# A change to a kernel

A Trainium2 kernel in raw Bass. Each change is traced through the code before it is run; then its result is given, and at the end why.

## The inputs

From the reference program:

~~~python
kernel_name = 'mk_sandwich_d1_jaxref_r2_0fa37c'
~~~

The reference program's inputs, by name, type and shape:

~~~text
L0_attn_x: float32 [1, 8192, 512]
L0_attn_in_proj_w: float32 [512, 1024]
L0_attn_in_proj_b: float32 [1024]
L0_attn_conv_w: float32 [512, 1, 3]
L0_attn_conv_b: float32 [512]
L0_attn_logit_a: float32 [512]
L0_attn_ssm_b: float32 [512]
L0_attn_ssm_c: float32 [512]
L0_attn_ssm_d: float32 [512]
L0_attn_out_proj_w: float32 [512, 512]
L0_attn_out_proj_b: float32 [512]
L0_attn_ln_w: float32 [512]
L0_attn_ln_b: float32 [512]
L0_ffn_W1: float32 [2048, 512]
L0_ffn_b1: float32 [2048]
L0_ffn_W2: float32 [512, 2048]
L0_ffn_b2: float32 [512]
~~~

## The kernel

This version passes the check below. Parts that the changes do not touch are left out, as marked.

~~~python
from contextlib import ExitStack
import concourse.bass as bass
from concourse import mybir
P = 128
D = 512
TT = 512
NB = TT // P
KC = D // P
LAG = 4
X_SLOTS = 4
G_SLOTS = 5
H_SLOTS = 6
T_SLOTS = 4
EPS = 1e-5
ACT_SCALE = 2048.0
F32 = mybir.dt.float32
F32R = mybir.dt.float32r
F16 = mybir.dt.float16
# ... lines 19 to 40 left out
FINAL = ((0, 2), (2, 3), (3, 4))
AT_V = (8.9, 8.95, 16.3, 17.2)
W1_CHUNK, W2_CHUNK = "w1", "w2"
ORDER = ([(W1_CHUNK, i) for i in range(8)] + [(W2_CHUNK, i) for i in range(4)] + [(W1_CHUNK, i) for i in range(8, 12)]
# ... lines 45 to 52 stand in the diff
        work()
def spread(at, step, works):
    return [(at + step * i, w) for i, w in enumerate(works)]
def build(nc, x, w_in, w_out, w1t, w2t, params, rows, out):
    T = x.shape[0]
    NT = T // TT
    FF = w1t.shape[1]
    FC = FF // P
# ... lines 61 to 66 left out
    w_out_d = w_out.rearrange("(k p) n -> p k n", p=P)
# ... lines 68 to 71 left out
    place = {chunk: o for o, chunk in enumerate(ORDER)}
    with ExitStack() as ctx:
        def sb(name, shape, dt=F32):
            return ctx.enter_context(nc.sbuf_tensor(name, shape, dt))
        def sem(name):
            return ctx.enter_context(nc.semaphore(name))
        win_hi = sb("win_hi", [P, KC, 2 * D], F16)
        win_lo = sb("win_lo", [P, KC, 2 * D], F16)
        wo_hi = sb("wo_hi", [P, KC, D], F32R)
        wo_lo = sb("wo_lo", [P, KC, D], F32R)
        w1 = sb("w1", [P, KC, FF], F8)
        w2 = sb("w2", [P, FC, D], F8)
# ... lines 84 to 89 stand in the diff
        tp = sb("tp", [P, T_SLOTS, 2, D], F16)
        hb = sb("hb", [P, NB, D])
        x1T = sb("x1T", [P, 2, 2 * KC, TT], F16)
        x3T = sb("x3T", [P, 2 * KC, TT], F16)
# ... lines 94 to 97 left out
        g_hi = sb("g_hi", [P, KC, TT], F32R)
# ... lines 99 to 104 left out
        wo_raw = x3T[:, :, :].rearrange("p k t -> p (k t)").bitcast(F32).rearrange("p (k n) -> p k n", k=KC)
# ... lines 106 to 112 left out
        rsc = sb("rsc", [P, 3, NB])
        c0 = sb("c0", [P, 4, NB])
        rs4 = sb("rs4", [P, NB])
        nm4 = sb("nm4", [P, NB])
        mhalf = sb("mhalf", [P, NB])
        carry = sb("carry", [P, KC])
        tmp4 = sb("tmp4", [P, 3, NB])
        ones = sb("ones", [P, P])
        wmax = sb("wmax", [P, 8])
        wrow = sb("wrow", [P, 4])
        sig = sb("sig", [P, 1])
# ... lines 124 to 134 left out
        f1b = [ctx.enter_context(nc.psum_tensor(f"f1b{i}", [P, 512], F32)) for i in range(2)]
        f2b = [ctx.enter_context(nc.psum_tensor(f"f2b{i}", [P, 512], F32)) for i in range(NB)]
        x_in = [sem(f"x_in{i}") for i in range(X_SLOTS)]
        x0_in = [sem(f"x0_in{j}") for j in range(NB)]
        par_in, wout_in, row_in = sem("par_in"), sem("wout_in"), sem("row_in")
# ... lines 140 to 145 left out
        const_ok, prep, pmx, pm1 = sem("const_ok"), sem("prep"), sem("pmx"), sem("pm1")
        win_h, win_l, wo_h, wo_l = sem("win_h"), sem("win_l"), sem("wo_h"), sem("wo_l")
        abs_ok = [sem("abs_ok_act"), sem("abs_ok_dve")]
        thr_ok, thr_mm, sign_ok, w_ok = sem("thr_ok"), sem("thr_mm"), sem("sign_ok"), sem("w_ok")
        par_ok, tanh_ok, b1_mm = sem("par_ok"), sem("tanh_ok"), sem("b1_mm")
        bn_ok = [sem(f"bn_ok{i}") for i in range(5)]
        mv_ok = [sem(f"mv_ok{i}") for i in range(5)]
        ve_ok, pool_ok = sem("ve_ok"), sem("pool_ok")
        rs_ok = [sem(f"rs_ok{i}") for i in range(5)]
        half_ok = [sem(f"half_ok{i}") for i in range(4)]
        xn_ok, x1_hi, x1_lo, v_mm, v_ok = sem("xn_ok"), sem("x1_hi"), sem("x1_lo"), sem("v_mm"), sem("v_ok")
        transposed = [sem(f"transposed{i}") for i in range(T_SLOTS)]
        left_ok, right_ok, edge_ok = sem("left_ok"), sem("right_ok"), sem("edge_ok")
# ... lines 159 to 164 stand in the diff
        f2_sum, fin_last, xc_ok = sem("f2_sum"), sem("fin_last"), sem("xc_ok")
        f1_mm, gelu_ok, hh_ok, hl_ok, f2_mm, f_ok, fn_ok, fin_ok = (
            sem("f1_mm"), sem("gelu_ok"), sem("hh_ok"), sem("hl_ok"), sem("f2_mm"), sem("f_ok"),
            sem("fn_ok"), sem("fin_ok"))
# ... lines 169 to 176 left out
        misc_no = {g: i for i, g in enumerate(groups)}
        reader = {"u": g_ok, "v": v_ok, "o": h_ok}
        blocks = [(kind, t, j) for kind, t in (("t1", 0), ("t1", 1), ("t1", 2), ("t3", 0)) for j in range(NB)]
        for s in STEPS:
            _, c, n, _ = tiles(s)
# ... lines 182 to 189 stand in the diff
        def bank(kind, t, i):
            if (kind, t) == ("v", 0):
                return f2b[i]
            if (kind, t) in (("v", 1), ("o", 0)):
                return (f1b + f2b[:2])[i]
            if (kind, t) in (("u", 0), ("v", 2)):
                return (misc + f2b[2:])[i]
# ... lines 197 to 202 stand in the diff
            return xs[:, NT % X_SLOTS] if c == NT - 1 else hb
        def xn_of(t, j):
            return (hb, yb, yb)[t][:, j, :] if t < 3 else xn[:, :]
        def mean_var(ln):
            return mv[:, ln, :, :]
# ... lines 208 to 215 left out
        def chunk_raw(o):
# ... lines 217 to 219 left out
            if o < N_RING:
                return xs[:, X_SLOTS - 1, o % RAW_SLOTS, :]
            return ring[:, 12 - (o - N_RING) % 2, :]
        def wait_chunk(eng, o):
            if N_KEPT <= o < N_RING:
                eng.wait_ge(ring_in[o % RAW_SLOTS], 16)
            if o >= N_RING:
                eng.wait_ge(pair_in[(o - N_RING) % 2], 16 * ((o - N_RING) // 2 + 1))
        def signs(o):
            return o // 4 + 1 if o < N_KEPT else N_KEPT // 4 + o - N_KEPT + 1
        block = ctx.enter_context(nc.Block())
        @block.sync
        def _(sp):
            def load_x(t):
                if t >= X_SLOTS:
                    sp.wait_ge(fin_ok, NB * (t - X_SLOTS + 1))
                if t == X_SLOTS - 2:
                    sp.wait_ge(win_l, 2 * KC)
                if t == X_SLOTS - 1:
                    sp.wait_ge(w_ok, N_RING)
                sp.dma_start(xs[:, t % X_SLOTS, :, :], x_d[t]).then_inc(x_in[t % X_SLOTS], 16)
            def load_w1(q):
                if q == 2:
                    sp.wait_ge(win_l, 2 * KC)
                sp.dma_start(w1_raw[q], w1_d[q]).then_inc(w1_in[q], 16)
# ... lines 245 to 252 left out
            def reload(o):
                if o < N_RING:
                    sp.wait_ge(w_ok, o - RAW_SLOTS + 1)
                    done = ring_in[o % RAW_SLOTS]
                else:
                    if o == N_RING + 1:
                        sp.wait_ge(w_ok, place[W2_CHUNK, 3] + 1)
                    elif o > N_RING + 1:
                        sp.wait_ge(w_ok, o - 1)
                    done = pair_in[(o - N_RING) % 2]
                sp.dma_start(chunk_raw(o), chunk_src(o)).then_inc(done, 16)
            def store(t, j):
                if t < NT - 1:
                    sp.wait_ge(fin_ok, NB * t + j + 1)
                else:
                    sp.wait_ge(fin_last, j + 1)
                sp.dma_start(out_d[t, j], hb[:, j, :]).then_inc(out_st[j], 16)
            def transpose(kind, t, j):
                if kind == "t1":
                    dst, split = x1T[:, t % 2], x1_lo
                    if t > 1 and j == 0:
# ... lines 274 to 282 stand in the diff
                r = block_no[kind, t, j] % T_SLOTS
                sp.wait_ge(split, NB * t + j + 1)
                sp.dma_start_transpose(dst[:, :, j * P:(j + 1) * P],
                                       tp[:, r].rearrange("p h d -> p (h d)")).then_inc(transposed[r], 16)
            def transposes(kind, t):
                for j in range(NB):
                    transpose(kind, t, j)
            sp.dma_start(par[:, :], params).then_inc(par_in, 16)
            for j in range(NB):
                sp.dma_start(xs[:, 0, j, :], x_d[0, :, j, :]).then_inc(x0_in[j], 16)
# ... lines 293 to 313 stand in the diff
            reload(N_RING + 2)
            transposes("t1", 3)
            for o in range(N_RING + 3, NCH):
                reload(o)
            transposes("t3", 1)
# ... lines 319 to 334 left out
        def _(pe):
# ... lines 336 to 353 left out
            def in_proj(kind, t, b, done):
                if b == 0:
                    wait_tile(pe, "t1", t)
# ... lines 357 to 362 left out
                for k in range(KC):
# ... lines 364 to 368 left out
                    mm = pe.matmul(o[:, :], wl, x1T[:, s_, k, :], start=False, stop=k == KC - 1)
                mm.then_inc(done, 1)
            def o(c, j):
                out_ = take("o", c, j)
                js = slice(j * P, (j + 1) * P)
                for k in range(KC):
                    pe.wait_ge(glo_ok, KC * c + k + 1)
                    pe.matmul(out_[:, :], g_hi[:, k, js], wo_hi[:, k, :], start=k == 0, stop=False)
                    pe.matmul(out_[:, :], g_hi[:, k, js], wo_lo[:, k, :], start=False, stop=False)
                    mm = pe.matmul(out_[:, :], g_lo[:, k, js], wo_hi[:, k, :], start=False, stop=k == KC - 1)
# ... lines 379 to 391 stand in the diff
                            mm.then_inc(o_mm, 1)
            def f1(t, j):
                i = FC * t + j
                if t == 0:
# ... lines 396 to 403 stand in the diff
                for k in range(KC):
                    w = w1[:, k, j * P:(j + 1) * P]
                    pe.matmul(b[:, :], w, src[:, k, :], start=k == 0, stop=False)
                    mm = pe.matmul(b[:, :], w, src[:, KC + k, :], start=False, stop=k == KC - 1)
                mm.then_inc(f1_mm, 1)
            def f2_last():
                for q in range(NB):
                    for j in range(FC - LAG, FC):
                        if q == 0:
                            pe.wait_ge(hl_ok, FC * (NT - 1) + j + 1)
                        i, qs = FC * (NT - 1) + j, slice(q * P, (q + 1) * P)
                        pe.matmul(f2b[q][:, :], h_hi[:, i % H_SLOTS, qs], w2[:, j, :], start=False, stop=False)
                        mm = pe.matmul(f2b[q][:, :], h_lo[:, i % H_SLOTS, qs], w2[:, j, :], start=False, stop=j == FC - 1)
                    mm.then_inc(f2_sum, 1)
            def f2(t, j):
# ... lines 419 to 428 left out
                for q in range(NB):
                    qs = slice(q * P, (q + 1) * P)
                    pe.matmul(f2b[q][:, :], h_hi[:, i % H_SLOTS, qs], w2[:, j, :], start=j == 0, stop=False)
                    mm = pe.matmul(f2b[q][:, :], h_lo[:, i % H_SLOTS, qs], w2[:, j, :], start=False, stop=j == FC - 1)
                mm.then_inc(f2_mm, 1)
            def warm(n):
                for _ in range(n):
                    pe.matmul(f1b[1][:, 0:P], ones[:, :], ones[:, :], start=True, stop=True)
            def setup_in_proj():
                pe.wait_ge(x1_hi, 2)
                warm(6)
                pe.wait_ge(pmx, KC + 1)
                pe.transpose(f2b[0][0:1, 0:P], wmax[:, 5:6], ident[:, :]).then_inc(pm1, 1)
                warm(4)
                pe.wait_ge(pmx, KC + 2)
                pe.matmul(f2b[1][:, 0:1], ones[0:1, :], wrow[0:1, 0:1], start=True, stop=True).then_inc(pm1, 1)
# ... lines 445 to 450 stand in the diff
                pe.matmul(thr_bank(m), ones[:, :], thr_s[:, m:m + 1], start=True, stop=True).then_inc(thr_mm, 1)
            def ffn_scale():
# ... lines 453 to 458 stand in the diff
                in_proj("v", 0, b, v_mm)
            in_proj("u", 0, 0, u_mm)
# ... lines 461 to 468 stand in the diff
                in_proj("v", 2, b, v_mm)
# ... lines 470 to 478 stand in the diff
                    for j in range(half(s)):
                        f1(fa, j)
# ... lines 481 to 486 stand in the diff
                for f in left:
                    f()
                if c is not None and s < NT:
# ... lines 490 to 501 left out
                left = [lambda j=j: f2(fa, j) for j in range(FC - LAG, FC)] if fa is not None else []
                if fa == NT - 1:
                    left = [f2_last]
# ... lines 505 to 512 left out
        def _(ve_):
            chain = [0]
            def link(ins):
                ins.then_inc(prep, 1)
                chain[0] += 1
                ve_.wait_ge(prep, chain[0])
            def stats(ln, t, j, src):
                if t > 0:
                    ve_.wait_ge(mv_ok[ln], NB * (t - 1) + j + 1)
                ve_.bn_stats(raw_stats(ln)[:, j, :], src).then_inc(bn_ok[ln], 1)
            def aggr(ln, t, j):
                ve_.wait_ge(bn_ok[ln], NB * t + j + 1)
                if t > 0:
                    ve_.wait_ge(rs_ok[ln], t)
                ve_.bn_aggr(mean_var(ln)[:, j, :], raw_stats(ln)[:, j, :]).then_inc(mv_ok[ln], 1)
# ... lines 528 to 535 stand in the diff
            def f_add(e, j):
                if e == NT - 1:
                    ve_.wait_ge(f2_sum, j + 1)
                elif j == 0:
                    ve_.wait_ge(f2_mm, FC * (e + 1))
                if e + 1 < NT - 1:
                    ve_.wait_ge(x3_lo, NB * (e + 1) + j + 1)
                else:
                    ve_.wait_ge(out_st[j], 16 * e)
                ve_.scalar_tensor_tensor(out=hb[:, j, :], in0=f2b[j][:, :], scalar=f_inv[:, 0:1], in1=b2_row,
                                         op0=ALU.mult, op1=ALU.add).then_inc(f_ok, 1)
# ... lines 547 to 553 left out
            def x_stats(n, j):
                if n == 0:
                    ve_.wait_ge(x0_in[j], 16)
                elif j == 0:
                    ve_.wait_ge(x_in[n % X_SLOTS], 16 * (n // X_SLOTS + (1 if n % X_SLOTS else 0)))
                stats(0, n, j, xs[:, n % X_SLOTS, j, :])
# ... lines 560 to 564 left out
            def taps(c, b, first):
                i = KC * c + b
                if first:
# ... lines 568 to 572 left out
                    src, w, done = v[:, c % 2, b, 0:TT], par[:, CW + b:CW + b + 1], tap0
                else:
# ... lines 575 to 579 left out
                    src, w, done = v[:, c % 2, b, 2:TT + 2], par[:, CW + 8 + b:CW + 9 + b], tap2
                dst = vl[:, b, :]
# ... lines 582 to 593 left out
            def y(c, b):
# ... lines 595 to 597 left out
                dst = yb[:, b, :]
# ... lines 599 to 607 left out
            def gate(c, b):
                i = KC * c + b
                ve_.wait_ge(sy_ok, i + 1)
                ve_.wait_ge(u_mm, i + 1)
                dst = yb[:, b, :]
                ve_.scalar_tensor_tensor(out=dst, in0=bank("u", c, b)[:, :], scalar=bu_sig[:, b:b + 1], in1=dst,
                                         op0=ALU.add, op1=ALU.mult).then_inc(g_ok, 1)
            def gate_lo(c, b):
                ve_.wait_ge(ghi_ok, KC * c + b + 1)
                ve_.tensor_tensor(g_lo[:, b, :], yb[:, b, :], g_hi[:, b, :].bitcast(F32),
                                  ALU.subtract).then_inc(glo_ok, 1)
            def t_lo(kind, t, j):
                src, ok, done = (xn_of(t, j), x1_hi, x1_lo) if kind == "t1" else (hb_of(t)[:, j, :], x3_hi, x3_lo)
                r = block_no[kind, t, j] % T_SLOTS
                ve_.wait_ge(ok, NB * t + j + 1)
                ve_.scalar_tensor_tensor(out=tp[:, r, 1, :], in0=src, scalar=ACT_SCALE, in1=tp[:, r, 0, :],
# ... lines 624 to 630 stand in the diff
            def h_stats(c, j):
                ve_.wait_ge(h_ok, NB * c + j + 1)
                stats(1, c, j, hb_of(c)[:, j, :])
            def norms(c):
                h, xsl = hb_of(c), xs[:, c % X_SLOTS]
                def wait_rstd(ln, j):
                    if c == 0 and j == 0:
                        ve_.wait_ge(half_ok[ln], 1)
                    elif j == (2 if c == 0 else 0):
                        ve_.wait_ge(rs_ok[ln], c + 1)
# ... lines 641 to 664 left out
            def less_shift(j):
                t = NT - 1
                xsj = xs[:, t % X_SLOTS, j, :]
                ve_.wait_ge(rs_ok[2], NT)
                ve_.tensor_scalar(xsj, xsj, c0[:, t % 4, j:j + 1], None, ALU.subtract).then_inc(xc_ok, 1)
            def setup_in_proj():
# ... lines 671 to 673 left out
                                      apply_absolute_value=True).then_inc(pmx, 1)
                ve_.wait_ge(pmx, KC)
                link(ve_.tensor_reduce(wmax[:, 4:5], wmax[:, 0:KC], AX.X, ALU.max))
# ... lines 677 to 685 stand in the diff
                ve_.wait_ge(pmx, KC + 3)
                link(ve_.reciprocal(wmax[:, 7:8], wmax[:, 6:7]))
            def setup_scales():
                link(ve_.tensor_scalar(inv_sig[:, :], wmax[:, 6:7], 1.0 / ACT_SCALE, None, ALU.mult))
                link(ve_.tensor_scalar(sig[:, :], wmax[:, 7:8], ACT_SCALE, None, ALU.mult))
                ve_.tensor_scalar(bu_sig[:, :], par[:, BIN:BIN + KC], sig[:, 0:1], None, ALU.mult).then_inc(par_ok, 1)
            def setup_split(i):
                k, hs = i % KC, (D if i < KC else 0)
                ve_.wait_ge(win_h, i + 1)
                ve_.scalar_tensor_tensor(out=win_lo[:, k, hs:hs + D], in0=wf[:, k, hs:hs + D],
                                         scalar=wmax[:, 7:8], in1=win_hi[:, k, hs:hs + D],
                                         op0=ALU.mult, op1=ALU.subtract).then_inc(win_l, 1)
# ... lines 698 to 722 left out
            def threshold(m):
                ve_.wait_ge(thr_mm, m + 1)
                link(ve_.tensor_scalar(thr[:, m:m + 1], thr_bank(m), 1.0 / (D * FF), 1e-8, ALU.mult, ALU.max))
                ve_.tensor_scalar(thr[:, m:m + 1], thr[:, m:m + 1], 0.5, None, ALU.mult).then_inc(thr_ok, 1)
                ve_.wait_ge(thr_ok, 2 * m + 2)
            def abs_sum(q):
                ve_.wait_ge(w1_in[q], 16)
                ve_.tensor_reduce(asum[:, q:q + 1], w1_raw[q].rearrange("p k n -> p (k n)"), AX.X, ALU.add,
                                  apply_absolute_value=True).then_inc(abs_ok[1], 1)
            def ternary(o):
                m = 0 if ORDER[o][0] == W1_CHUNK else 1
                wait_chunk(ve_, o)
                ve_.wait_ge(sign_ok, signs(o))
                ve_.scalar_tensor_tensor(out=chunk_dst(o), in0=chunk_raw(o), scalar=thr[:, m:m + 1],
                                         in1=chunk_dst(o), op0=ALU.is_gt, op1=ALU.min,
                                         saturate=False).then_inc(w_ok, 1)
# ... lines 739 to 749 stand in the diff
            for k in range(KC):
                setup_split(KC + k)
            setup_scales()
            setup_out_proj(0)
            t_lo("t1", 1, 0)
            setup_out_proj(1)
            t_lo("t1", 1, 1)
# ... lines 757 to 769 left out
            y(0, 0)
            taps(0, 1, False)
            threshold_sum(0)
# ... lines 773 to 778 stand in the diff
            taps(0, 3, False)
            y(0, 2)
# ... lines 781 to 795 stand in the diff
            def first_norm(kind, js):
                for j in js:
                    first[NB * kind + j][1]()
            pairs = range(0, 2), range(2, 4)
            for js in pairs:
                for j in js:
                    h_add(0, j)
                    h_stats(0, j)
                for j in js:
                    aggr(1, 0, j)
            for js in pairs:
                for kind in (A1, A2, B_STATS, B_AGGR):
                    first_norm(kind, js)
            threshold_sum(1)
# ... lines 810 to 821 stand in the diff
                items = []
                if e is not None and e != NT - 3:
                    items += epilogue(e)
                if s == NT:
                    items += norms(c) + [(at, lambda j=j: t_lo("t3", c, j)) for j, at in enumerate(AT_T3_LO_LAST)]
# ... lines 827 to 911 left out
            for j in range(NB):
                ve_.wait_ge(fn_ok, NB * e + j + 1)
                ve_.tensor_tensor(hb[:, j, :], hb[:, j, :], xs[:, e % X_SLOTS, j, :], ALU.add).then_inc(fin_last, 1)
        @block.scalar
        def _(act):
# ... lines 917 to 924 stand in the diff
                               bias=par[:, B1 + j:B1 + j + 1], scale=1.0 / ACT_SCALE).then_inc(gelu_ok, 1)
# ... lines 926 to 931 stand in the diff
                               scale=f_sc[:, 0:1]).then_inc(hh_ok, 1)
            def ffn(t, js):
                return (spread(js[0], 1, [lambda j=j: gelu(t, j) for j in js])
                        + spread(js[0] + 1.1, 1, [lambda j=j: hi(t, j) for j in js]))
            def ffn_norm(e, j):
                if j == 0:
                    act.wait_ge(rs_ok[4], e + 1)
                act.activation(hb[:, j, :], hb[:, j, :], ACT.Identity, bias=nm4[:, j:j + 1],
                               scale=rs4[:, j:j + 1]).then_inc(fn_ok, 1)
            def centre_tap(c, b):
# ... lines 942 to 946 left out
                act.activation(vl[:, b, :], v[:, c % 2, b, 1:TT + 1], ACT.Identity,
                               bias=par[:, CB + b:CB + b + 1], scale=par[:, CW + 4 + b:CW + 5 + b]).then_inc(tap1, 1)
            def d_conv(c, b):
# ... lines 950 to 955 left out
                act.activation(yb[:, b, :], vl[:, b, :], ACT.Copy,
                               scale=par[:, SD + b:SD + b + 1]).then_inc(dv_ok, 1)
            def residual(c, j):
# ... lines 959 to 964 left out
                act.activation(hb_of(c)[:, j, :], xs[:, c % X_SLOTS, j, :], ACT.Identity, bias=nm1[:, c % 4, j:j + 1],
                               scale=rs1[:, c % 4, j:j + 1]).then_inc(res_ok, 1)
# ... lines 967 to 969 left out
            def gate_hi(c, b):
                act.wait_ge(g_ok, KC * c + b + 1)
                if b == 0 and c > 0:
                    act.wait_ge(o_mm, NB * c)
                act.activation(g_hi[:, b, :], yb[:, b, :], ACT.Copy).then_inc(ghi_ok, 1)
            def norm_x(n, j):
                i = NB * n + j
                if j == 0:
                    act.wait_ge(rs_ok[0], n + 1)
                if n == 2:
# ... lines 980 to 985 stand in the diff
                src, ok, done = (xn_of(t, j), xn_ok, x1_hi) if kind == "t1" else (hb_of(t)[:, j, :], n3_ok, x3_hi)
                m = block_no[kind, t, j]
                act.wait_ge(ok, NB * t + j + 1)
# ... lines 989 to 994 stand in the diff
            def silu_v(n, b):
                act.wait_ge(v_mm, KC * n + b + 1)
                if n == 0 and b == 0:
                    act.wait_ge(prep, 3)
# ... lines 999 to 1004 left out
                act.activation(v[:, n % 2, b, 1:TT + 1], bank("v", n, b)[:, :], ACT.Silu,
                               bias=par[:, BIN + KC + b:BIN + KC + b + 1], scale=inv_sig[:, 0:1]).then_inc(v_ok, 1)
# ... lines 1007 to 1016 left out
            def sign_w1(q):
                sign_block(w1[:, :, q * 512:(q + 1) * 512], w1_raw[q], w1_in[q], 0)
# ... lines 1019 to 1023 left out
            def split_in(i):
                k, hs = i % KC, (D if i < KC else 0)
                act.wait_ge(prep, 2)
                act.activation(win_hi[:, k, hs:hs + D], wf[:, k, hs:hs + D], ACT.Copy,
                               scale=wmax[:, 7:8]).then_inc(win_h, 1)
            def split_out(k):
                act.wait_ge(wout_in, 16)
# ... lines 1031 to 1036 stand in the diff
                split_in(i)
            for k in range(KC):
# ... lines 1039 to 1044 stand in the diff
            abs_sum(0, 3, w1_raw[3], w1_in[3])
            silu_v(1, 0)
            d_conv(0, 0)
            silu_v(1, 1)
# ... lines 1049 to 1054 left out
            silu_y(0, 1)
            gate_hi(0, 0)
            d_conv(0, 3)
            silu_y(0, 2)
# ... lines 1059 to 1067 stand in the diff
            for b in range(KC):
# ... lines 1069 to 1080 stand in the diff
            for s in STEPS:
                fa, c, n, e = tiles(s)
                items = []
                if e is not None:
                    items += [(at, lambda j=j: ffn_norm(e, j)) for j, at in enumerate(AT_F_NORM)]
                if c is not None and s < NT:
                    items += [(at, lambda b=b: d_conv(c, b)) for b, at in enumerate(AT_D_CONV)]
# ... lines 1088 to 1141 left out
        def _(pool):
            chain = [0]
            def link(ins):
                ins.then_inc(pool_ok, 1)
                chain[0] += 1
                pool.wait_ge(pool_ok, chain[0])
            def rstd(ln, t, dst, last, js=slice(0, NB), done=None):
                pool.wait_ge(mv_ok[ln], NB * t + js.stop)
                link(pool.tensor_scalar(ve[:, ln, js], mean_var(ln)[:, js, 1], EPS, None, ALU.add))
                ins = pool.tensor_tensor(dst, ve[:, ln, js], mhalf[:, js], ALU.pow)
                if last:
                    ins.then_inc(done or rs_ok[ln], 1)
                else:
                    link(ins)
# ... lines 1156 to 1167 left out
            def rstd_f(e):
# ... lines 1169 to 1173 left out
                pool.tensor_scalar(nm4[:, :], tmp4[:, 2, :], -1.0, None, ALU.mult).then_inc(rs_ok[4], 1)
            def rstd_last(js):
                pool.wait_ge(fn_ok, NB * (NT - 1))
                rstd(4, NT - 1, rs4[:, js], False, js)
                link(pool.tensor_tensor(tmp4[:, 1, js], mean_var(4)[:, js, 0], rs4[:, js], ALU.mult))
                pool.tensor_scalar(nm4[:, js], tmp4[:, 1, js], -1.0, None, ALU.mult).then_inc(rs_ok[4], 1)
            def finish(e, j):
                pool.wait_ge(fn_ok, NB * e + j + 1)
                pool.tensor_tensor(hb[:, j, :], hb[:, j, :], xs[:, e % X_SLOTS, j, :], ALU.add).then_inc(fin_ok, 1)
            def keep_state(c, b):
                i = KC * c + b
# ... lines 1185 to 1194 stand in the diff
                if n < NT:
                    pool.wait_ge(v_ok, KC * (n + 1))
                if n < NT:
                    pool.wait_ge(tap2, KC * (n - 1))
# ... lines 1199 to 1206 left out
            pool.memset(ident[:, :], 0.0).then_inc(const_ok, 1)
            pool.memset(ones[:, :], 1.0).then_inc(const_ok, 1)
            pool.wait_ge(const_ok, 2)
            pool.affine_select(out=ident[:, :], in_=ident[:, :], compare_op=ALU.not_equal, fill=1.0, base=0,
                               pattern=[[-1, P]], channel_multiplier=1).then_inc(const_ok, 1)
            link(pool.memset(mhalf[:, :], -0.5))
# ... lines 1213 to 1221 stand in the diff
            keep_state(0, 0)
            first_edge(2)
            keep_state(0, 1)
# ... lines 1225 to 1227 left out
            keep_state(0, 3)
            halves = slice(0, 2), slice(2, NB)
            for i, js in enumerate(halves):
# ... lines 1231 to 1238 stand in the diff
                items = []
                if s == NT - 1:
                    edges(NT)
                if e is not None:
                    rstd_f(e)
                if s == NT:
                    rstd(1, c, rsc[:, 0, :], True)
# ... lines 1246 to 1293 left out
~~~

## The check

Each version is built for the chip and then run in the instruction-level simulator with its race detector on. The run must end, and the outputs must be finite and agree with the reference within bounds. A version can fail by a data race, a semaphore race, a deadlock, NaN or inf, wrong values, a read of memory that it has not written, or a refusal by the build. The simulator fills memory that was never written with NaN and refuses most reads of bytes that still belong to an earlier tile. The race detector takes semaphore waits and drains, with what follows from them, as order. Queue order serves between TensorE's matmuls and transposes, except in the row-tile case below; on another engine it does not order a compute instruction's write after an earlier compute instruction's read, whatever the distance. It also counts as data races, when nothing orders them, two engines on one PSUM bank and 32-partition quadrant, reads included; two matmuls from different row tiles of one tiling mode into one bank and quadrant; and two Pool instructions in which different Q7 cores both read or both write the same 16 partitions, the cores being counted from each operand's start partition. A wait on an engine's compute instruction covers its earlier compute instructions. Most reads of SBUF or PSUM bytes last written under another tensor's name are refused, padding included.

## Change 1, to the kernel above

~~~diff
--- before.py
+++ after.py
@@ -45,8 +45,8 @@
          + [(W2_CHUNK, i) for i in range(4, 9)] + [(W1_CHUNK, i) for i in range(12, 16)]
          + [(W2_CHUNK, i) for i in range(9, 16)])
 N_KEPT, N_RING = 16, 20
-FIRST, SECOND = range(12, 21), range(25, 32)
-AT_TERNARY = {12: 1.21, 13: 1.22, 14: 1.23, 15: 1.24, 16: 4.4, 17: 5.4, 18: 5.6, 19: 6.6, 20: 7.5,
+FIRST, SECOND = range(9, 21), range(25, 32)
+AT_TERNARY = {9: 1.21, 10: 1.215, 11: 1.216, 12: 1.21, 13: 1.22, 14: 1.23, 15: 1.24, 16: 4.4, 17: 5.4, 18: 5.6, 19: 6.6, 20: 7.5,
               25: 10.5, 26: 11.5, 27: 12.5, 28: 13.2, 29: 14.25, 30: 15.25, 31: 16.0}
 def run(items):
     for _, work in sorted(items, key=lambda item: item[0]):
@@ -84,6 +84,7 @@
         row = sb("row", [P, 4, D])
         ob_row, lnw_row, lnb_row, b2_row = (row[:, i, :] for i in range(4))
         ident = sb("ident", [P, P])
+        ident_h = sb("ident_h", [P, P], F16)
         par = sb("par", [P, NPAR])
         xs = sb("xs", [P, X_SLOTS, NB, D])
         xn = sb("xn", [P, D])
@@ -159,6 +160,7 @@
         tap1, tap0, tap2, scan_ok, carry_ok, dv_ok, y_ok, sy_ok, u_mm, g_ok, ghi_ok, glo_ok = (
             sem("tap1"), sem("tap0"), sem("tap2"), sem("scan_ok"), sem("carry_ok"), sem("dv_ok"),
             sem("y_ok"), sem("sy_ok"), sem("u_mm"), sem("g_ok"), sem("ghi_ok"), sem("glo_ok"))
+        ob_ok, ident_ok, x3_mm, x3_cp = sem("ob_ok"), sem("ident_ok"), sem("x3_mm"), sem("x3_cp")
         res_ok, resb_ok, o_mm, h_ok, a1_ok, a2_ok, x1_ok, n3_ok, x3_hi, x3_lo = (
             sem("res_ok"), sem("resb_ok"), sem("o_mm"), sem("h_ok"), sem("a1_ok"), sem("a2_ok"),
             sem("x1_ok"), sem("n3_ok"), sem("x3_hi"), sem("x3_lo"))
@@ -182,8 +184,14 @@
             blocks += [("t1", n, j) for j in range(NB)] if n is not None else []
             blocks += [("t3", c, j) for j in range(NB)] if c is not None else []
         block_no = {b: i for i, b in enumerate(blocks)}
+        by_dma = [sum(blocks[i][:2] != ("t3", 0) for i in range(m % T_SLOTS, m + 1, T_SLOTS)) for m in range(len(blocks))]
+        halves_x3 = [(h, j) for js in ((0, 1), (2, 3)) for h in range(2) for j in js]
         def wait_transposed(eng, m):
-            eng.wait_ge(transposed[m % T_SLOTS], 16 * (m // T_SLOTS + 1))
+            kind, t, j = blocks[m]
+            if (kind, t) == ("t3", 0):
+                eng.wait_ge(x3_mm, halves_x3.index((1, j)) + 1)
+            else:
+                eng.wait_ge(transposed[m % T_SLOTS], 16 * by_dma[m])
         def wait_tile(eng, kind, t):
             for j in range(NB - T_SLOTS, NB):
                 wait_transposed(eng, block_no[kind, t, j])
@@ -197,6 +205,8 @@
             return misc[misc_no[kind, t, i] % 2]
         def thr_bank(m):
             return (f1b[0], f2b[KC - 1])[m][:, 0:1]
+        def x3_bank(n):
+            return (f1b + f2b[:2])[n % 4]
         def x3T_of(t):
             return x1T[:, t % 2] if t == NT - 2 else x3T
         def hb_of(c):
@@ -274,9 +284,7 @@
                         sp.wait_ge(u_mm, KC * (t - 1))
                 else:
                     dst, split = x3T_of(t), x3_lo
-                    if t == 0 and j == 0:
-                        sp.wait_ge(abs_ok[0], 6)
-                    elif t == NT - 2 and j == 0:
+                    if t == NT - 2 and j == 0:
                         sp.wait_ge(u_mm, KC * (t + 1))
                     elif t > 0 and j == 0:
                         sp.wait_ge(f1_mm, FC * min(t, NT - 2))
@@ -293,21 +301,20 @@
             for k in range(KC):
                 sp.dma_start(wf[:, k, :], w_in_d[:, k, :]).then_inc(win_in[k], 16)
             load_x(1)
+            sp.dma_start(wo_raw, w_out_d).then_inc(wout_in, 16)
             transposes("t1", 0)
-            sp.dma_start(wo_raw, w_out_d).then_inc(wout_in, 16)
             sp.dma_start(row[:, :, :], rows.partition_broadcast(P)).then_inc(row_in, 16)
             load_w1(0)
+            load_w1(1)
             load_x(2)
-            load_w1(1)
-            transposes("t1", 1)
             load_w1(3)
             load_w1(2)
+            transposes("t1", 1)
             load_w2(0, 1, w2_raw[0])
             load_w2(1, 2, w2_raw[1])
             transposes("t1", 2)
             load_w2(2, 0, w2_raw[0])
             load_w2(3, 3, w2_raw[1])
-            transposes("t3", 0)
             for o in range(N_KEPT, N_RING + 2):
                 reload(o)
             load_x(3)
@@ -379,13 +386,16 @@
                 mm.then_inc(o_mm, 1)
             def o_first():
                 outs = [take("o", 0, j) for j in range(NB)]
+                pe.wait_ge(ob_ok, 1)
+                pe.wait_ge(thr_ok, 2)
+                for j in range(NB):
+                    pe.matmul(outs[j][:, :], ones[0:1, :], xn[0:1, :], start=True, stop=False)
                 pe.wait_ge(wo_l, KC)
-                pe.wait_ge(thr_ok, 2)
                 for k in range(KC):
                     pe.wait_ge(glo_ok, k + 1)
                     for j in range(NB):
                         js = slice(j * P, (j + 1) * P)
-                        pe.matmul(outs[j][:, :], g_hi[:, k, js], wo_hi[:, k, :], start=k == 0, stop=False)
+                        pe.matmul(outs[j][:, :], g_hi[:, k, js], wo_hi[:, k, :], start=False, stop=False)
                         pe.matmul(outs[j][:, :], g_hi[:, k, js], wo_lo[:, k, :], start=False, stop=False)
                         mm = pe.matmul(outs[j][:, :], g_lo[:, k, js], wo_hi[:, k, :], start=False, stop=k == KC - 1)
                         if k == KC - 1:
@@ -396,8 +406,10 @@
                     pe.wait_ge(w_ok, place[W1_CHUNK, KC * (j // BQ) + KC - 1] + 1)
                 if i < 2:
                     pe.wait_ge(h_ok, i + 1)
-                if j == 0:
+                if j == 0 and t > 0:
                     wait_tile(pe, "t3", t)
+                elif j == 0:
+                    pe.wait_ge(x3_cp, len(halves_x3))
                 if i >= 2:
                     pe.wait_ge(gelu_ok, i - 1)
                 b, src = f1b[i % 2], x3T_of(t)
@@ -445,6 +457,16 @@
                 warm(4)
                 pe.wait_ge(x1_lo, 3)
                 warm(16)
+            def transpose_x3(n):
+                h, j = halves_x3[n]
+                pe.wait_ge((x3_hi, x3_lo)[h], j + 1)
+                if n >= 4:
+                    pe.wait_ge(x3_cp, n - 3)
+                src = tp[:, block_no["t3", 0, j] % T_SLOTS, h]
+                for k in range(KC):
+                    mm = pe.matmul(x3_bank(n)[:, k * P:(k + 1) * P], src[:, k * P:(k + 1) * P], ident_h[:, :],
+                                   start=True, stop=True)
+                mm.then_inc(x3_mm, 1)
             def threshold(m):
                 pe.wait_ge(v_ok, KC + 1 if m == 0 else 3 * KC)
                 pe.wait_ge(thr_ok, 2 * m + 1)
@@ -453,6 +475,7 @@
                 pe.wait_ge(par_ok, 3)
                 pe.matmul(f1b[0][:, 0:1], ones[:, :], b1_sum[:, :], start=True, stop=True).then_inc(b1_mm, 1)
             pe.wait_ge(const_ok, 3)
+            pe.wait_ge(ident_ok, 1)
             ffn_scale()
             setup_in_proj()
             for b in range(KC):
@@ -461,8 +484,8 @@
             in_proj("u", 0, 1, u_mm)
             for b in range(KC):
                 in_proj("v", 1, b, v_mm)
+            threshold(0)
             in_proj("u", 0, 2, u_mm)
-            threshold(0)
             in_proj("u", 0, 3, u_mm)
             o_first()
             for b in range(KC):
@@ -470,9 +493,9 @@
             in_proj("u", 1, 0, u_mm)
             in_proj("u", 1, 1, u_mm)
             threshold(1)
-            pe.wait_ge(x3_lo, 3)
-            pe.wait_ge(h_ok, 2)
-            warm(24)
+            pe.wait_ge(h_ok, NB)
+            for n in range(len(halves_x3)):
+                transpose_x3(n)
             for s in STEPS:
                 fa, c, n, _ = tiles(s)
                 if fa is not None:
@@ -481,6 +504,10 @@
                         if j >= LAG:
                             f2(fa, j - LAG)
                 left = [lambda j=j: f2(fa, j) for j in range(half(s) - LAG, half(s))] if fa is not None and s < NT else []
+                if c == 1:
+                    for f in left[:2]:
+                        f()
+                    left = left[2:]
                 if c is not None and s < NT:
                     for b in range(2 if c == 1 else 0, KC):
                         in_proj("u", c, b, u_mm)
@@ -528,8 +555,8 @@
             def lo(t, j):
                 i = FC * t + j
                 ve_.wait_ge(hh_ok, i + 1)
-                if i == 0:
-                    ve_.wait_ge(w_ok, place[W2_CHUNK, 3] + 1)
+                if i < H_SLOTS:
+                    ve_.wait_ge(w_ok, place[W2_CHUNK, i // 2] + 1)
                 ve_.scalar_tensor_tensor(out=h_lo[:, i % H_SLOTS, :], in0=gg[:, i % G_SLOTS, :],
                                          scalar=f_sc[:, 0:1], in1=h_hi[:, i % H_SLOTS, :],
                                          op0=ALU.mult, op1=ALU.subtract).then_inc(hl_ok, 1)
@@ -624,7 +651,8 @@
                                          op0=ALU.mult, op1=ALU.subtract).then_inc(done, 1)
             def h_add(c, j):
                 ve_.wait_ge(o_mm, NB * c + j + 1)
-                ve_.wait_ge(resb_ok, NB * c + j + 1)
+                if c > 0:
+                    ve_.wait_ge(resb_ok, NB * (c - 1) + j + 1)
                 dst = hb_of(c)[:, j, :]
                 ve_.scalar_tensor_tensor(out=dst, in0=bank("o", c, j)[:, :], scalar=inv_sig[:, 0:1],
                                          in1=dst, op0=ALU.mult, op1=ALU.add).then_inc(h_ok, 1)
@@ -677,9 +705,11 @@
                 ve_.tensor_scalar(wmax[:, 5:6].bitcast(U32), wmax[:, 4:5].bitcast(U32), 0x7F800000, None,
                                   ALU.bitwise_and).then_inc(pmx, 1)
                 t_lo("t1", 0, 0)
+                t_lo("t1", 0, 1)
                 ve_.wait_ge(pm1, 1)
                 ve_.tensor_reduce(wrow[0:1, 0:1], f2b[0][0:1, 0:P], AX.X, ALU.max).then_inc(pmx, 1)
-                t_lo("t1", 0, 1)
+                t_lo("t1", 0, 2)
+                t_lo("t1", 0, 3)
                 ve_.wait_ge(pm1, 2)
                 ve_.tensor_scalar(wmax[:, 6:7], f2b[1][:, 0:1], 2.0 ** -100, 2.0 ** -13,
                                   ALU.max, ALU.mult).then_inc(pmx, 1)
@@ -739,11 +769,11 @@
             run(ln1(0))
             setup_params()
             setup_in_proj()
-            t_lo("t1", 0, 2)
-            t_lo("t1", 0, 3)
+            x_stats(1, 0)
             for k in range(KC):
                 setup_split(k)
-                x_stats(1, k)
+                if k:
+                    x_stats(1, k)
             for j in range(NB):
                 aggr(0, 1, j)
             ffn_scale()
@@ -773,6 +803,7 @@
             scan(0, 1)
             taps(0, 2, False)
             y(0, 1)
+            threshold(0)
             ve_.wait_ge(par_ok, 8)
             gate(0, 0)
             scan(0, 2)
@@ -781,15 +812,14 @@
             gate_lo(0, 0)
             gate(0, 1)
             scan(0, 3)
-            threshold(0)
+            gate_lo(0, 1)
             y(0, 3)
-            gate_lo(0, 1)
             gate(0, 2)
+            gate(0, 3)
             gate_lo(0, 2)
-            t_lo("t1", 2, 0)
-            gate(0, 3)
             gate_lo(0, 3)
-            for j in range(1, NB):
+            for j in range(NB):
+                ternary(j)
                 t_lo("t1", 2, j)
             first = norms(0)
             A1, A2, B_STATS, B_AGGR, X1, C_STATS, C_AGGR, N3 = range(8)
@@ -810,12 +840,13 @@
             for js in pairs:
                 for kind in (X1, C_STATS, C_AGGR):
                     first_norm(kind, js)
+            for j in pairs[0]:
+                t_lo("t3", 0, j)
+            first_norm(N3, pairs[1])
             threshold(1)
-            for js in pairs:
-                first_norm(N3, js)
-                for j in js:
-                    t_lo("t3", 0, j)
-            for o in range(12):
+            for j in pairs[1]:
+                t_lo("t3", 0, j)
+            for o in range(4, 9):
                 ternary(o)
             for s in STEPS:
                 fa, c, n, e = tiles(s)
@@ -917,8 +948,8 @@
             def gelu(t, j):
                 i = FC * t + j
                 act.wait_ge(f1_mm, i + 1)
-                if i == 0:
-                    act.wait_ge(w_ok, 8)
+                if i < G_SLOTS:
+                    act.wait_ge(w_ok, i + 1)
                 if i >= G_SLOTS:
                     act.wait_ge(hl_ok, i - G_SLOTS + 1)
                 act.activation(gg[:, i % G_SLOTS, :], f1b[i % 2][:, :], ACT.Gelu,
@@ -926,6 +957,8 @@
             def hi(t, j):
                 i = FC * t + j
                 act.wait_ge(gelu_ok, i + 1)
+                if i < H_SLOTS:
+                    act.wait_ge(w_ok, 5 + i // 2 + 1)
                 if i >= H_SLOTS:
                     act.wait_ge(f2_mm, i - H_SLOTS + 1)
                 act.activation(h_hi[:, i % H_SLOTS, :], gg[:, i % G_SLOTS, :], ACT.Copy,
@@ -980,6 +1013,8 @@
                     act.wait_ge(glo_ok, j + 1)
                 elif i > 3 * NB:
                     act.wait_ge(x1_lo, i)
+                elif i == 3 * NB:
+                    act.wait_ge(o_mm, NB)
                 act.activation(xn_of(n, j), xs[:, n % X_SLOTS, j, :], ACT.Identity, bias=nm1[:, n % 4, j:j + 1],
                                scale=rs1[:, n % 4, j:j + 1]).then_inc(xn_ok, 1)
             def t_hi(kind, t, j):
@@ -989,6 +1024,21 @@
                 if m >= T_SLOTS:
                     wait_transposed(act, m - T_SLOTS)
                 act.activation(tp[:, m % T_SLOTS, 0, :], src, ACT.Copy, scale=ACT_SCALE).then_inc(done, 1)
+            def out_bias():
+                act.wait_ge(row_in, 16)
+                act.wait_ge(prep, 4)
+                act.activation(xn[0:1, :], ob_row[0:1, :], ACT.Copy, scale=sig[0:1, 0:1]).then_inc(ob_ok, 1)
+            def copy_x3(n):
+                h, j = halves_x3[n]
+                act.wait_ge(x3_mm, n + 1)
+                if n == 0:
+                    act.wait_ge(abs_ok[0], 6)
+                act.activation(x3T[:, h * KC:(h + 1) * KC, j * P:(j + 1) * P],
+                               x3_bank(n)[:, :].rearrange("p (k t) -> p k t", k=KC), ACT.Copy).then_inc(x3_cp, 1)
+            def n3_first(j):
+                act.wait_ge(half_ok[3], 1)
+                act.activation(hb[:, j, :], xs[:, 0, j, :], ACT.Identity, bias=nm4[:, j:j + 1],
+                               scale=rsc[:, 2, j:j + 1]).then_inc(n3_ok, 1)
             def front(n, j):
                 norm_x(n, j)
                 t_hi("t1", n, j)
@@ -1031,6 +1081,8 @@
                 act.activation(wo_hi[:, k, :], wo_raw[:, k, :], ACT.Copy).then_inc(wo_h, 1)
             act.wait_ge(par_in, 16)
             act.activation(a_par[:, :], par[:, LA:LA + KC], ACT.Tanh, scale=0.5).then_inc(tanh_ok, 1)
+            act.wait_ge(const_ok, 3)
+            act.activation(ident_h[:, :], ident[:, :], ACT.Copy).then_inc(ident_ok, 1)
             for j in range(NB):
                 front(0, j)
             for i in range(2 * KC):
@@ -1039,6 +1091,7 @@
                 split_out(k)
             for j in range(NB):
                 front(1, j)
+            out_bias()
             for b in range(KC):
                 silu_v(0, b)
                 centre_tap(0, b)
@@ -1059,9 +1112,9 @@
             gate_hi(0, 1)
             silu_y(0, 3)
             gate_hi(0, 2)
-            front(2, 0)
             gate_hi(0, 3)
-            for j in range(1, NB):
+            sign_w1(0)
+            for j in range(NB):
                 front(2, j)
             abs_sum(2, 4, w2_raw[0], w2_in[0])
             abs_sum(3, 5, w2_raw[1], w2_in[1])
@@ -1069,12 +1122,17 @@
                 centre_tap(1, b)
             abs_sum(4, 6, w2_raw[0], w2_in[2])
             abs_sum(5, 7, w2_raw[1], w2_in[3])
-            sign_w1(0)
             for b in range(KC):
                 silu_v(2, b)
             sign_w1(1)
-            for j in range(NB):
-                t_hi("t3", 0, j)
+            n3_first(0)
+            n3_first(1)
+            for js in ((0, 1), (2, 3)):
+                for j in js:
+                    t_hi("t3", 0, j)
+                for n in range(len(halves_x3)):
+                    if halves_x3[n][1] in js:
+                        copy_x3(n)
             act.wait_ge(abs_ok[0], 6)
             sign_block(w2[:, 0:4, :], w2_raw[0], w2_in[2], 1)
             sign_w1(2)
@@ -1185,10 +1243,7 @@
                 pool.wait_ge(scan_ok, i + 1)
                 pool.tensor_copy(carry[:, b:b + 1], vl[:, b, TT - 1:TT]).then_inc(carry_ok, 1)
             def add_bias(c, j):
-                if c > 0:
-                    pool.wait_ge(res_ok, NB * (c - 1) + j + 1)
-                else:
-                    pool.wait_ge(x1_lo, j + 1)
+                pool.wait_ge(res_ok, NB * (c - 1) + j + 1)
                 dst = hb_of(c)[:, j, :]
                 pool.tensor_tensor(dst, dst, ob_row, ALU.add).then_inc(resb_ok, 1)
             def edges(n):
@@ -1213,9 +1268,6 @@
             pool.memset(v[:, 0, :, 0:1], 0.0).then_inc(left_ok, 1)
             rstd_x(0)
             rstd_x(1)
-            pool.wait_ge(row_in, 16)
-            for j in range(NB):
-                add_bias(0, j)
             rstd_x(2)
             first_edge(0)
             first_edge(1)
@@ -1231,8 +1283,11 @@
                 rstd(1, 0, rsc[:, 0, js], True, js, (half_ok[1], rs_ok[1])[i])
             for i, js in enumerate(halves):
                 rstd_b_half(js, (half_ok[2], rs_ok[2])[i])
-            for i, js in enumerate(halves):
-                rstd(3, 0, rsc[:, 2, js], True, js, (half_ok[3], rs_ok[3])[i])
+            js = halves[0]
+            rstd(3, 0, rsc[:, 2, js], False, js)
+            link(pool.tensor_tensor(tmp4[:, 1, js], mean_var(3)[:, js, 0], rsc[:, 2, js], ALU.mult))
+            pool.tensor_scalar(nm4[:, js], tmp4[:, 1, js], -1.0, None, ALU.mult).then_inc(half_ok[3], 1)
+            rstd(3, 0, rsc[:, 2, halves[1]], True, halves[1])
             edges(2)
             for s in STEPS:
                 fa, c, n, e = tiles(s)
~~~

### Trace

1. The hunks, in order.
- `FIRST` becomes `range(9, 21)`, with `AT_TERNARY` keys 9, 10 and 11.
- New tensor `ident_h` (F16, 256 bytes per partition) and four new semaphores: `ob_ok`, `ident_ok`, `x3_mm`, `x3_cp`.
- `by_dma`, `halves_x3`, `wait_transposed` and `x3_bank`.
- SP: the t3/0 transposes and their `abs_ok` wait go. `wo_raw`, `load_w1(1)`, `load_w1(3)`, `load_w1(2)` and the t1/1 transposes change places.
- PE: a bias matmul in `o_first`, a new f1 wait, `transpose_x3`, an `ident_ok` wait, `threshold(0)` earlier, `warm(24)` gone, two f2 before the u projections when `c == 1`.
- DVE: `lo` waits, `h_add` without `resb_ok` for c = 0, `t_lo`, `x_stats`, `threshold` and `ternary` moved, N3 only for j = 2, 3.
- ACT: `gelu`/`hi` waits, the `norm_x` wait, `out_bias`, `copy_x3`, `n3_first`, `ident_h`, `sign_w1(0)` earlier.
- Pool: `add_bias(0, j)` gone; `nm4` built for the first half.

2. Ternary order. `sorted` is stable on the key, so times 1.21, 1.215, 1.216, 1.21, 1.22 give the order 9, 12, 10, 11, 13. With 0..8 done earlier, `w_ok` is 10 after chunk 9, 11 after 12, 12 after 10, 13 after 11. Counts 11 and 12 therefore no longer name chunks 10 and 11.
Every waiter on those counts needs a look.

3. `reload(21)` writes `ring[:, 11]` after `w_ok >= place[W2_CHUNK, 3] + 1` = 12, one short of chunk 11. On SP, `reload(16..19)` come first with `o - RAW_SLOTS + 1`; `RAW_SLOTS` is left out. The slot row `xs[:, X_SLOTS - 1, o % RAW_SLOTS, :]` has NB = 4 places, which gives 13..16. The wait for 16 precedes `reload(21)`, so chunk 11 has been read.

4. `lo(0, 4)` waits for `w_ok >= 11`, which covers chunks 9 and 12 but not 10. If `h_lo` slots 4 and 5 lie on ring place 10, as the waits suggest, is the DVE write ordered after the DVE read by `ternary(10)`? Queue order does not serve. `ternary(16)` at 4.4 waits on `ring_in[0]`, whose DMA was issued after `w_ok >= 13`. A `lo(4)` placed after `ternary(16)` on DVE follows that wait, and the chain orders it. The exact time of `lo` is left out.

5. `lo(2)` waits for 10, which is chunk 9; `lo(0)` for 9, already reached. `lo(2)` would hang only if placed before 1.21, while `hi(2)` is at 3.1. f2(0, 2) reading `w2[:, 2]` must also follow `lo(2)`, hence `ternary(10)`, through `hl_ok`. `gelu(i)` waits for i + 1 and `hi(i)` for 6, 6, 7, 7, 8, 8: all chunks below 9, still in order.

6. Early `ternary(0..3)`. They need thr column 0, written by DVE `threshold(0)` earlier and waited through `thr_ok`, and `sign_ok >= 1`, from `sign_w1(0)`, which now precedes `front(2, j)`. `t_lo("t1", 2, j)` then needs those fronts, whose `glo_ok` waits are met by the four earlier `gate_lo`. No cycle appears. `ternary(8)` needs `sign_ok` 3; ACT reaches that after its x3 copies, which need `t_lo` t3 2 and 3, placed before it on DVE.

7. `threshold(0)`. PE writes `f1b[0]` after `v_ok >= 5`, so v(1, 0) has been evacuated. `o_first` waits `thr_ok >= 2` before its first matmul there, so the DVE read is over. DVE waits for `thr_mm` before `gate(0, 0)`; PE needs only v tile 1 and `silu_v(1, 0)`, which come before any gate.

8. The bias. `out_bias` writes `xn[0:1]` as `ob_row * sig` after `prep >= 4`, where the links count reduce, reciprocal, `inv_sig`, `sig`. PE waits `ob_ok`, then K = 1 with `ones[0:1, :]` and `start=True`; later matmuls have `start=False`, so they add (the Trainium skill's PSUM page: a write without the first flag accumulates where the bit is set). `h_add` multiplies by `inv_sig`, the inverse of `sig`, so the bias returns unscaled. The next writer of `xn`, `norm_x(3, 0)`, has i = 12 and waits `o_mm >= 4`. That closes the reuse.

9. `h_add(0, j)` without `resb_ok`: hb was read by `t_hi` and `t_lo` of tile 0. `o_mm` follows `glo_ok`, issued on DVE after those reads, so the write is ordered. For c = 1 the wait is j + 1, and `add_bias(1, j)` gives the first increments. Other `resb_ok` waits, if any, are left out.

10. N3. `n3_ok` now has two producers. ACT gives 1 and 2; DVE N3(2) comes after `t_lo` t3 0 and 1, which wait for `x3_hi` 1 and 2, issued by ACT after both. No wait can be met by the wrong engine. `n3_first` reads `nm4` and `rsc` columns 0 and 1 after `half_ok[3]`. Pool links the pow and product before the negation, so the bias is −mean·rstd. Pool's `mv_ok[3] >= 2` wait also covers X1 on `xs[:, 0, j]`.

11. x3 transposes. lhsT is a 128-column F16 slice of `tp`, the moving operand `ident_h`, the output fp32 columns k·128 of one bank. Each `start=True` clears bits only, so the other columns keep their data. Banks are f1b0, f1b1, f2b0, f2b1; `h_ok >= 4` frees the o banks, and n = 4 waits `x3_cp >= 1`, n = 7 waits 4. DVE's threshold read uses f2b3, a different bank. Destination `x3T[:, h*KC + k, j*P...]` matches what f1 reads at k and KC + k.

12. Deadlock there? ACT: `t_hi` 0, 1, copies 0..3 (needing `x3_lo` 2), `t_hi` 2 (needing `n3_ok` 3). DVE: `t_lo` 0, 1, N3(2, 3), `threshold(1)`, `t_lo` 2, 3. PE does `threshold(1)` before the transposes and needs only earlier work. All advance. The old `abs_ok[0] >= 6` guard on x3T is in `copy_x3(0)`, and f1 waits `x3_cp` 8.

13. `wait_transposed`. t1/2 blocks 8..11 wait 48. Block 12 waits `x3_mm` 3, 13 waits 4, 14 waits 7, 15 waits 8. Block 16 counts four DMAs on slot 0, so 64, matching the removed DMA. tp reuse after t3/0 is ordered by the matmul itself.

14. `ident_h` is written after `const_ok >= 3` and PE waits `ident_ok` before anything; both writers stand in front of every wait on PE.

15. SP order. `load_w1(1)` and `load_w1(3)` lose the earlier `win_l` and t1/1 waits respectively. Where `w1_raw` lies is left out. `load_x(2)` and `load_w1(2)` still wait `win_l`; chunks 4..7 look like ring places 4..7. Whether `w1_raw[3]` shares bytes with `wo_raw`, read until `wo_l`, cannot be told from the printed lines.

16. The `c == 1` f2 pair runs before u(1, 2), so it needs `lo(13)` ahead of `gate(1, 2)` on DVE. u(1, 2) already followed f1(15) and f2(11), so a gate that late is the natural place; its time is left out.

17. Weighing. No printed line gives a certain fault. The riskiest new access is the `h_lo` slot 4 write against `ternary(10)`, likely closed by a wait on the reload that followed `w_ok >= 13`. The residual risk is the hidden place of `w1_raw[3]`, which would be a data race. The version is expected to pass.

Verdict before the run: it passes the check (chance of passing: 69 in 100).

### Result

The version passed the check. It also gave the right result on a Trainium2 chip.

## Why change 1 passed

A near version failed with a data race:

~~~text
RaceCondition: Serialization hazard (transpose DMA then transpose DMA): the earlier instruction completes at semaphore $176 >= 16 and engine Activation has only waited for $176 >= 0 when the current instruction issues; two descriptor streams (different issuing engines or SWDGE queues) may have crossbar transposes in flight at the same time. On trn2 both complete with status ok while whole source rows can land in the wrong columns of both destinations. Make that engine wait for the value the earlier instruction completes at, its full completion count: a smaller count, or waiting only until the earlier instruction has issued, is not enough.
Earlier instruction:
[cut]
~~~

From that version to this one (the hunks that bear on the fault; 14 others are left out):

~~~diff
--- before.py
+++ after.py
@@ -184,6 +185,12 @@
             blocks += [("t3", c, j) for j in range(NB)] if c is not None else []
         block_no = {b: i for i, b in enumerate(blocks)}
+        by_dma = [sum(blocks[i][:2] != ("t3", 0) for i in range(m % T_SLOTS, m + 1, T_SLOTS)) for m in range(len(blocks))]
+        halves_x3 = [(h, j) for js in ((0, 1), (2, 3)) for h in range(2) for j in js]
         def wait_transposed(eng, m):
-            eng.wait_ge(transposed[m % T_SLOTS], 16 * (m // T_SLOTS + 1))
+            kind, t, j = blocks[m]
+            if (kind, t) == ("t3", 0):
+                eng.wait_ge(x3_mm, halves_x3.index((1, j)) + 1)
+            else:
+                eng.wait_ge(transposed[m % T_SLOTS], 16 * by_dma[m])
         def wait_tile(eng, kind, t):
             for j in range(NB - T_SLOTS, NB):
@@ -229,21 +238,4 @@
         def signs(o):
             return o // 4 + 1 if o < N_KEPT else N_KEPT // 4 + o - N_KEPT + 1
-        def transpose(eng, kind, t, j):
-            if kind == "t1":
-                dst, split = x1T[:, t % 2], x1_lo
-                if t > 1 and j == 0:
-                    eng.wait_ge(u_mm, KC * (t - 1))
-            else:
-                dst, split = x3T_of(t), x3_lo
-                if t == 0 and j == 0:
-                    eng.wait_ge(abs_ok[0], 6)
-                elif t == NT - 2 and j == 0:
-                    eng.wait_ge(u_mm, KC * (t + 1))
-                elif t > 0 and j == 0:
-                    eng.wait_ge(f1_mm, FC * min(t, NT - 2))
-            r = block_no[kind, t, j] % T_SLOTS
-            eng.wait_ge(split, NB * t + j + 1)
-            eng.dma_start_transpose(dst[:, :, j * P:(j + 1) * P],
-                                   tp[:, r].rearrange("p h d -> p (h d)")).then_inc(transposed[r], 16)
         block = ctx.enter_context(nc.Block())
         @block.sync
@@ -286,7 +278,22 @@
                     sp.wait_ge(fin_last, j + 1)
                 sp.dma_start(out_d[t, j], hb[:, j, :]).then_inc(out_st[j], 16)
+            def transpose(kind, t, j):
+                if kind == "t1":
+                    dst, split = x1T[:, t % 2], x1_lo
+                    if t > 1 and j == 0:
+                        sp.wait_ge(u_mm, KC * (t - 1))
+                else:
+                    dst, split = x3T_of(t), x3_lo
+                    if t == NT - 2 and j == 0:
+                        sp.wait_ge(u_mm, KC * (t + 1))
+                    elif t > 0 and j == 0:
+                        sp.wait_ge(f1_mm, FC * min(t, NT - 2))
+                r = block_no[kind, t, j] % T_SLOTS
+                sp.wait_ge(split, NB * t + j + 1)
+                sp.dma_start_transpose(dst[:, :, j * P:(j + 1) * P],
+                                       tp[:, r].rearrange("p h d -> p (h d)")).then_inc(transposed[r], 16)
             def transposes(kind, t):
                 for j in range(NB):
-                    transpose(sp, kind, t, j)
+                    transpose(kind, t, j)
             sp.dma_start(par[:, :], params).then_inc(par_in, 16)
             for j in range(NB):
@@ -296,6 +303,5 @@
             load_x(1)
             sp.dma_start(wo_raw, w_out_d).then_inc(wout_in, 16)
-            for j in (0, 1, 3):
-                transpose(sp, "t1", 0, j)
+            transposes("t1", 0)
             sp.dma_start(row[:, :, :], rows.partition_broadcast(P)).then_inc(row_in, 16)
             load_w1(0)
@@ -310,6 +316,4 @@
             load_w2(2, 0, w2_raw[0])
             load_w2(3, 3, w2_raw[1])
-            for j in (0, 1, 3):
-                transpose(sp, "t3", 0, j)
             for o in range(N_KEPT, N_RING + 2):
                 reload(o)
@@ -452,4 +458,14 @@
                 pe.wait_ge(x1_lo, 3)
                 warm(16)
+            def transpose_x3(n):
+                h, j = halves_x3[n]
+                pe.wait_ge((x3_hi, x3_lo)[h], j + 1)
+                if n >= 4:
+                    pe.wait_ge(x3_cp, n - 3)
+                src = tp[:, block_no["t3", 0, j] % T_SLOTS, h]
+                for k in range(KC):
+                    mm = pe.matmul(x3_bank(n)[:, k * P:(k + 1) * P], src[:, k * P:(k + 1) * P], ident_h[:, :],
+                                   start=True, stop=True)
+                mm.then_inc(x3_mm, 1)
             def threshold(m):
                 pe.wait_ge(v_ok, KC + 1 if m == 0 else 3 * KC)
@@ -1010,4 +1029,11 @@
                 act.wait_ge(prep, 4)
                 act.activation(xn[0:1, :], ob_row[0:1, :], ACT.Copy, scale=sig[0:1, 0:1]).then_inc(ob_ok, 1)
+            def copy_x3(n):
+                h, j = halves_x3[n]
+                act.wait_ge(x3_mm, n + 1)
+                if n == 0:
+                    act.wait_ge(abs_ok[0], 6)
+                act.activation(x3T[:, h * KC:(h + 1) * KC, j * P:(j + 1) * P],
+                               x3_bank(n)[:, :].rearrange("p (k t) -> p k t", k=KC), ACT.Copy).then_inc(x3_cp, 1)
             def n3_first(j):
                 act.wait_ge(half_ok[3], 1)
@@ -1056,7 +1082,8 @@
             act.wait_ge(par_in, 16)
             act.activation(a_par[:, :], par[:, LA:LA + KC], ACT.Tanh, scale=0.5).then_inc(tanh_ok, 1)
+            act.wait_ge(const_ok, 3)
+            act.activation(ident_h[:, :], ident[:, :], ACT.Copy).then_inc(ident_ok, 1)
             for j in range(NB):
                 front(0, j)
-            transpose(act, "t1", 0, 2)
             for i in range(2 * KC):
                 split_in(i)
@@ -1101,7 +1128,10 @@
             n3_first(0)
             n3_first(1)
-            for j in range(NB):
-                t_hi("t3", 0, j)
-            transpose(act, "t3", 0, 2)
+            for js in ((0, 1), (2, 3)):
+                for j in js:
+                    t_hi("t3", 0, j)
+                for n in range(len(halves_x3)):
+                    if halves_x3[n][1] in js:
+                        copy_x3(n)
             act.wait_ge(abs_ok[0], 6)
             sign_block(w2[:, 0:4, :], w2_raw[0], w2_in[2], 1)
~~~

All the printed `sp.dma_start_transpose(...)` calls sit in one function of the SP block, so the crossbar transposes of this version form one stream. The tile `("t3", 0)` uses no crossbar: `transpose_x3` multiplies by `ident_h` on TensorE, and `copy_x3` moves the result into `x3T`.

The near version split tile 0. SP ran `for j in (0, 1, 3)`, and ACT ran `transpose(act, "t1", 0, 2)` after its four fronts. The only wait there was `eng.wait_ge(split, NB * t + j + 1)`, that is `x1_lo >= 3`. It proves that the source halves in `tp` are written and says nothing about SP's transposes. The message reports this: Activation had waited for 0 on a semaphore that completes at 16. The pair is likely the t1 one, since 16 is the first count of a `transposed` semaphore. The `("t3", 0)` split came later, after ACT's waits on those semaphores in `t_hi`. Here `transposes("t1", 0)` keeps all four blocks on SP.

The rule is in the message and in the Trainium skill's DMA page: a second transposing stream must wait for the first one's full completion count, or both destinations may be silently corrupted.

The count that also had to change is `by_dma`: block 16 waits for 64, the fourth DMA on its slot, since block 12 no longer gives one.

The trace in hindsight. Step 13 decided most: its counts 48, 3, 4, 7, 8 and 64 recount correctly, with steps 11 and 12 for banks and progress.

Step 7 is false in "PE needs only v tile 1 and `silu_v(1, 0)`": `threshold(0)` also has `pe.wait_ge(thr_ok, 2 * m + 1)`, a wait for 1, likely met by `threshold_sum(0)`, which stands before it on DVE.

The trace did not ask whether the transposes stay on one stream, the hazard the near version met.

Steps 3 and 4 rested on `RAW_SLOTS`, steps 4 and 5 on the times of `lo`, step 15 on the place of `w1_raw[3]`, all left out. Step 16 is false in its numbers: `lo(13)`, `f1(15)` and `f2(11)` take `half(s)` to be `FC`, 16. The later list `left` runs `f2(fa, j)` over `range(FC - LAG, FC)` in the same step, and `f_add` counts `FC` products per tile, so `half(s)` must be smaller there; the pair is `half(s) - 4` and `half(s) - 3`. The pass shows no race or hang there in the simulator run.

To carry over. When DMA transposes move between SP and ACT, check that the second stream waits for the first one's full completion count; when some leave the DMA path, recount the per-slot semaphore values.
